# Tie-break ages carried as an extra row of the transposed one-hots, a third one-hot slot, and the last three groups' normalisation split between ScalarE and VectorE

A Trainium2 kernel in raw Bass, reviewed for correctness before it was run.

## The reference

~~~python
import numpy as np
import jax
import jax.numpy as jnp
def _softmax(x, axis=-1):
    return jax.nn.softmax(x, axis=axis)
def _gelu(x):
    return jax.nn.gelu(x, approximate=True)
def _silu(x):
    return jax.nn.silu(x)
def _sigmoid(x):
    return jax.nn.sigmoid(x)
def _layernorm(x, axis=-1, eps=1e-05):
    m = jnp.mean(x, axis=axis, keepdims=True)
    v = jnp.var(x, axis=axis, keepdims=True)
    return (x - m) / jnp.sqrt(v + eps)
def _scatter_add(tgt, idx, src, axis=0):
    return tgt.at[idx].add(src)
def _segment_sum(src, seg, n):
    return jax.ops.segment_sum(src, seg, n)
kernel_name = 'mk_gnn_resnorm_d1_gnn_r64_0eac73'
def setup_inputs(seed: int=0):
    np.random.seed(seed)
    _w = jnp.asarray
    def _rec_inputs():
        import jax
        import jax.numpy as jnp
        _gk = jax.random.key(seed)
        x = -0.000202 + 1 * jax.random.normal(jax.random.fold_in(_gk, 1), (100000, 128), jnp.float32)
        src = jax.random.randint(jax.random.fold_in(_gk, 2), (50000,), 0, 100000, jnp.int32)
        dst = jnp.minimum((100000 * jax.random.uniform(jax.random.fold_in(_gk, 3), (50000,)) ** 2.0).astype(jnp.int32), 99999)
        _o = jnp.argsort(dst, stable=True)
        src = src[_o]
        dst = dst[_o]
        return (x, src, dst)
    x, src, dst = _rec_inputs()
    def _L0_gnn_setup():
        import jax, jax.numpy as jnp
        import numpy as np
        N_NODES = 50000
        N_EDGES = 12500
        IN_CH = 128
        OUT_CH = 128
        key = jax.random.key(seed)
        k1, k2, k3, k4 = jax.random.split(key, 4)
        x = jax.random.normal(k1, (N_NODES, IN_CH), dtype=jnp.float32)
        edge_index = jax.random.randint(k2, (2, N_EDGES), 0, N_NODES, dtype=jnp.int64)
        W = jax.random.normal(k3, (OUT_CH, IN_CH), dtype=jnp.float32) / np.sqrt(IN_CH)
        b = jax.random.normal(k4, (OUT_CH,), dtype=jnp.float32) * 0.01
        agg_weight = jnp.ones((1,), dtype=jnp.float32)
        return {'x': x, 'edge_index': edge_index, 'W': W, 'b': b, 'agg_weight': agg_weight}
    _L0_gnn_all = _L0_gnn_setup()
    _L0_gnn_in = {k: v for k, v in _L0_gnn_all.items() if k in ('W', 'b', 'agg_weight')}
    del _L0_gnn_all
    return {'x': x, 'src': src, 'dst': dst, 'L0_gnn_W': _L0_gnn_in['W'], 'L0_gnn_b': _L0_gnn_in['b'], 'L0_gnn_agg_weight': _L0_gnn_in['agg_weight']}
def reference(x, src, dst, L0_gnn_W, L0_gnn_b, L0_gnn_agg_weight):
    import jax
    import jax.numpy as jnp
    def _L0_gnn_ref(x, edge_index, W, b, agg_weight):
        import jax, jax.numpy as jnp
        import numpy as np
        N_NODES = 50000
        N_EDGES = 12500
        IN_CH = 128
        OUT_CH = 128
        row, col = (edge_index[0], edge_index[1])
        messages = jnp.einsum('ei,oi->eo', x[col], W) + b
        out = jax.ops.segment_sum(messages * agg_weight, row, num_segments=x.shape[0])
        return out
    edge_index = jnp.stack([src, dst])
    x = _layernorm(x + _L0_gnn_ref(x, edge_index, L0_gnn_W, L0_gnn_b, L0_gnn_agg_weight), axis=-1)
    return x
_drawn_inputs = setup_inputs
def setup_inputs(seed=0):
    import zlib
    import numpy as np
    out = dict(_drawn_inputs(seed))
    spreads = {}
    factors = {'L0_gnn_b': 8.0}
    for name, (base, spread) in spreads.items():
        noise = np.random.default_rng([zlib.crc32(name.encode()), seed]).standard_normal(out[name].shape)
        drawn = base * np.exp(spread * noise) if base else spread * noise
        out[name] = jnp.asarray(drawn.astype(out[name].dtype))
    for name, factor in factors.items():
        out[name] = (out[name] * factor).astype(out[name].dtype)
    return out
~~~

## The kernel before

This version passed the check below.

Parts that the change does not touch are left out, as marked.

~~~python
import concourse.bass as bass
from concourse import mybir
from contextlib import ExitStack
def gnn_resnorm_kernel(nc, x, src, dst, W, b, agg_weight, hi_scratch, place_scratch, out, most=128):
    f32, i32 = mybir.dt.float32, mybir.dt.int32
    bf16, f16, f32r = mybir.dt.bfloat16, mybir.dt.float16, mybir.dt.float32r
    ALU, ACT, AX = mybir.AluOpType, mybir.ActivationFunctionType, mybir.AxisListType.X
    P = 128
    N, D = x.shape
    E = src.shape[0]
    GN = 4 * P
    G = N // GN
    PL = (N - G * GN) // 4
    GA = G + 1
    SPAN_G, LISTS = 8, 17
    SPAN_N = SPAN_G * GN
    SPAN_BITS = 12
    PERIODS = -(-GA // SPAN_G)
    TAIL = 144
    FIRST = [-(-SPAN_N * k // LISTS) for k in range(LISTS + 1)]
    NB = LISTS * (PERIODS - 1) + sum(FIRST[k] < (GA - (PERIODS - 1) * SPAN_G) * GN for k in range(LISTS))
    WIN = [(FIRST[k] - TAIL) % GN for k in range(LISTS)]
    WIDTH = [FIRST[k + 1] - FIRST[k] + TAIL for k in range(LISTS)]
    SW = max(WIDTH) + max(WIDTH) % 2
    TAIL_FROM = SPAN_N - LISTS * TAIL
    CLASS = [[k for k in range(LISTS) if max(FIRST[k] - TAIL, 0) // GN == u] for u in range(SPAN_G)]
    CLASS_OF = [next(u for u in range(SPAN_G) if k in CLASS[u]) for k in range(LISTS)]
    LAST_IN = [[k for k in range(LISTS) if (FIRST[k + 1] - 1) // GN == u] for u in range(SPAN_G)]
    PARTS = []
# ... lines 30 to 36 left out
    LO = 16
    LO_BITS = 4
    HI = 56
    NS = HI * LO // 2
    C = -(-E // P)
    BC = 16
    HC = BC // 2
    B = -(-C // BC)
    CA = B * BC
    KB = 4
    BY_PE = [11] * (B - 2) + [14, C - (B - 1) * BC]
    SCATTERS = C - sum(BY_PE)
    PAD = 1 << 17
    FULL = 1 << 30
    RING = 8
    R = 8
    RO = 4
    RX = 2
    XR = 1
    AHEAD = 8
    STORE_LAG = 7
    EPS = 1e-5
    assert NS > NB and 1 << SPAN_BITS == SPAN_N and 1 << LO_BITS == LO and CA <= KB * P and GN == 512 and NB <= 512 and N <= 1 << 17
    ctx = ExitStack()
    with ctx:
        def sb(name, shape, dt=f32):
            return ctx.enter_context(nc.sbuf_tensor(name, shape, dt))
        def sem(name):
            return ctx.enter_context(nc.semaphore(name))
        def at_least(eng, s, count):
            if not isinstance(count, int) or count > 0:
                eng.wait_ge(s, count)
        ones = sb("ones", [P, P])
        ident = sb("ident", [P, P])
        earlier = sb("earlier", [P, P])
        ident_bf = sb("ident_bf", [P, P], bf16)
        age_row = sb("age_row", [P, P], bf16)
        age_col = sb("age_col", [P, 4, P], bf16)
        row_no = sb("row_no", [P, 1], i32)
        first_row = sb("first_row", [P, 1])
        second_row = sb("second_row", [P, 1])
        first_part = sb("first_part", [P, 1])
        second_part = sb("second_part", [P, 1])
        row_gap = sb("row_gap", [P, 1])
        half_step = sb("half_step", [P, 1])
        iota_nb = sb("iota_nb", [P, NB], f16)
        iota_win = sb("iota_win", [P, 2 * GN], f16)
        iota_hi = sb("iota_hi", [P, HI, 2], bf16)
        part = sb("part", [P, 1])
        part_half = sb("part_half", [P, 1])
        upper_half = sb("upper_half", [P, 1])
# ... lines 88 to 143 left out
        with ExitStack() as sorting:
            def sort_sb(name, shape, dt):
                return sorting.enter_context(nc.sbuf_tensor(name, shape, dt))
            oh_lo = sort_sb("oh_lo", [P, B, BC // 2, LO, 2], bf16)
            oh_hi = sort_sb("oh_hi", [P, B, BC // 2, HI, 2], bf16)
            hi_row = sort_sb("hi_row", [P, 2, HC * P], bf16)
            oh_hiT = sort_sb("oh_hiT", [P, 2, HC * P], bf16)
            same_hi = sort_sb("same_hi", [P, 4, 4, P], bf16)
            oh_t = sort_sb("oh_t", [P, RING, NB], bf16)
            oh_s1 = sort_sb("oh_s1", [P, RING, P], bf16)
            oh_s2 = sort_sb("oh_s2", [P, RING, P], bf16)
        h = sb("h", [P, R, 4, D])
        y = sb("y", [P, R, 4, D])
# ... lines 157 to 182 left out
        bank = [ctx.enter_context(nc.psum_tensor(f"bank{i}", [P, 512], f32)) for i in range(8)]
        TABLES = bank[0:2]
        PREFIX = bank[2:4]
        SORT = bank[4:6]
        SAME = bank[6:8]
        AGG, OUT, DEG = bank[0:2], bank[2:4] + bank[6:8], bank[4:6]
# ... lines 189 to 211 left out
        s_mxT = sem("s_mxT")
        s_over = sem("s_over")
        s_ratio = sem("s_ratio")
        s_decoded = sem("s_decoded")
        s_hrow = [sem(f"s_hrow{i}") for i in range(2)]
        s_hiT = sem("s_hiT")
        s_prefix = sem("s_prefix")
        s_bnow = sem("s_bnow")
        s_same = sem("s_same")
        s_samec = sem("s_samec")
        s_q = sem("s_q")
        s_own = sem("s_own")
        s_place_at = sem("s_place_at")
# ... lines 225 to 248 left out
        s_out = sem("s_out")
        s_h = sem("s_h")
        s_stats = sem("s_stats")
        s_std = sem("s_std")
        s_rstd = sem("s_rstd")
        s_y = sem("s_y")
        z_seed = sem("z_seed")
        z_init = sem("z_init")
        z_xg = sem("z_xg")
        z_hg = sem("z_hg")
        z_pT = sem("z_pT")
        z_xgT = sem("z_xgT")
        z_msg_ps = sem("z_msg_ps")
# ... lines 262 to 283 left out
        def hi_of(k, i):
            return oh_hi[:, k, i // 2, :, i % 2]
        def lo_of(k, i):
            return oh_lo[:, k, i // 2, :, i % 2]
        def before_tile(k, i):
            return sum(BY_PE[:k]) + i
        def rounds(stages, first=0):
            for i in range(first, GA + max(lag for _, lag in stages)):
                for stage, lag in stages:
                    g = i - lag
                    if 0 <= g < GA:
                        stage(g, g % R, g // R, g // SPAN_G, g // SPAN_G % RX, g // SPAN_G // RX)
        assert STORE_LAG < R and R % SPAN_G == 0 and AHEAD < RX * SPAN_G and max(WIDTH) <= GN
        block = ctx.enter_context(nc.Block())
        @block.sync
        def _(sp):
            sp.wait_ge(s_fill, 2)
            full = E // (P * P)
            r = (E - full * P * P) // P
# ... lines 303 to 310 left out
            sp.dma_start(w_sb[:], W).then_inc(s_w, 16)
            sp.dma_start(b_bc[:], b.rearrange("(o d) -> o d", o=1).broadcast_to([P, D])).then_inc(s_w, 16)
            sp.dma_start(aw[:], agg_weight.rearrange("(o d) -> o d", o=1).broadcast_to([P, 1])).then_inc(s_w, 16)
            sp.wait_ge(s_hi_rows, 1)
            sp.dma_start(hi_scratch.rearrange("(k r p) -> r k p", r=P, p=P), hi_rows[:]).then_inc(s_scratch, 16)
            sp.wait_ge(s_scratch, 16)
            def load_rows(k):
                at_least(sp, s_hiT, k - 1)
                for half in range(2):
                    first = (2 * k + half) * (HC * P)
                    sp.dma_start(hi_row[half * 64:half * 64 + 64, k % 2], hi_scratch[first:first + HC * P].rearrange(
                        "(o n) -> o n", o=1).broadcast_to([64, HC * P])).then_inc(s_hrow[k % 2], 16)
            load_rows(0)
            load_rows(1)
            blank = place_scratch[0:P * NB].rearrange("(p t) w -> p (t w)", p=P)
            sp.wait_ge(s_blank, 1)
            sp.dma_start(blank, scattered[:].rearrange("p t w -> p (t w)")).then_inc(s_blanked, 16)
            sp.wait_ge(s_excess, 1)
            sp.dma_start(excess_row[:].rearrange("o (h c) -> o h c", h=HI), excess[:]).then_inc(s_excess_row, 16)
            sp.wait_ge(s_spill, 1)
            sp.dma_start(spilled[:], spill_row[:, 0:NS].rearrange("o (h c) -> o h c", h=HI)).then_inc(s_spilled, 16)
            for k in range(2, B):
                load_rows(k)
            def load(g, u, n, period, m, mn):
                at_least(sp, s_h, g - R + 1)
                if g == G:
                    sp.dma_start(xt[0:PL, u], x[G * GN:N, :].rearrange("(p j) d -> p j d", j=4)).then_inc(s_x[u], 16)
                else:
                    sp.dma_start(xt[:, u], x[bass.ds(g * GN, GN), :].rearrange("(p j) d -> p j d", j=4)
# ... lines 340 to 357 left out
                    pass_group(g, out[bass.ds(g * GN, GN), :].rearrange("(p j) d -> p j d", j=4), P)
                pass_group(G, out[G * GN:N, :].rearrange("(p j) d -> p j d", j=4), PL)
                sp.wait_ge(z_store, G * 16 + 32)
            with sp.Else():
                sp.wait_ge(s_place, C - SCATTERS)
                def store(g, u, n, period, m, mn):
                    sp.wait_ge(s_y, 4 * g + 4)
                    if g == G:
                        sp.dma_start(out[G * GN:N, :].rearrange("(p j) d -> p j d", j=4), y[0:PL, u]).then_inc(s_st[u], 16)
                    else:
                        sp.dma_start(out[bass.ds(g * GN, GN), :].rearrange("(p j) d -> p j d", j=4), y[:, u]
                                     ).then_inc(s_st[u], 16)
                rounds([(load, 0), (store, STORE_LAG)], STORE_LAG)
                for u in range(R):
                    sp.wait_ge(s_st[u], 16 * len(range(u, GA, R)))
        @block.gpsimd
        def _(pool):
            nc.gpsimd.memset(src_rows, PAD).then_inc(s_fill, 1)
            nc.gpsimd.memset(dst_rows, PAD).then_inc(s_fill, 1)
            nc.gpsimd.memset(ones[:], 1.0).then_inc(s_made, 1)
            nc.gpsimd.memset(scattered[:], 0.0).then_inc(s_blank, 1)
            nc.gpsimd.iota(iota_hi[:], [[1, HI], [0, 2]], base=0, channel_multiplier=0,
                           allow_small_or_imprecise_dtypes=True).then_inc(s_const, 1)
            nc.gpsimd.iota(part[:], [[0, 1]], base=0, channel_multiplier=1,
                           allow_small_or_imprecise_dtypes=True).then_inc(s_const, 1)
            pool.wait_ge(s_made, 1)
            nc.gpsimd.affine_select(out=ident[:], in_=ones[:], compare_op=ALU.is_equal, fill=0.0, base=0,
                                    pattern=[[-1, P]], channel_multiplier=1).then_inc(s_const, 1)
            nc.gpsimd.affine_select(out=earlier[:], in_=ones[:], compare_op=ALU.is_gt, fill=0.0, base=0,
                                    pattern=[[-1, P]], channel_multiplier=1).then_inc(s_const, 1)
            nc.gpsimd.memset(half_step[:], -float(P)).then_inc(s_const, 1)
            nc.gpsimd.iota(iota_nb[:], [[1, NB]], base=0, channel_multiplier=0,
                           allow_small_or_imprecise_dtypes=True).then_inc(s_const, 1)
            nc.gpsimd.iota(iota_win[:].rearrange("p (a n) -> p a n", a=2), [[0, 2], [1, GN]], base=0, channel_multiplier=0,
                           allow_small_or_imprecise_dtypes=True).then_inc(s_const, 1)
            nc.gpsimd.memset(eps[:], EPS).then_inc(s_const, 1)
            nc.gpsimd.memset(guard[:], float(P)).then_inc(s_made, 1)
            pool.wait_ge(s_made, 2)
            nc.gpsimd.affine_select(out=guard[:], in_=guard[:], compare_op=ALU.is_equal, fill=0.0, base=-2 * NB,
                                    pattern=[[1, LO]], channel_multiplier=LO).then_inc(s_const, 1)
            nc.gpsimd.memset(ones_deg[:], 1.0).then_inc(s_const, 1)
            nc.gpsimd.memset(zero_row[:], 0.0).then_inc(s_const, 1)
            nc.gpsimd.memset(origin[:], 0.0).then_inc(s_const, 1)
            nc.gpsimd.memset(before_now[:], 0.0).then_inc(s_const, 1)
            pool.wait_ge(s_const, 13)
            pool.wait_ge(s_cvt, 6)
            nc.gpsimd.tensor_copy(src_idx[:], src_col[:]).then_inc(z_init, 1)
            nc.gpsimd.tensor_copy(dst_idx[:], dst_col[:]).then_inc(z_init, 1)
            pool.wait_ge(s_blanked, 16)
            for k in range(B - 1):
                pool.wait_ge(s_row, k + 1)
                pool.nop(nofuse=True)
                for i in range(BY_PE[k], BC):
                    nc.gpsimd.indirect_dma_start(
                        out=place_scratch, out_offset=bass.IndirectOffsetOnAxis(ap=place_row[:, k, i:i + 1], axis=0),
                        in_=word_col[:, k * BC + i], in_offset=None).then_inc(s_scatter, 16)
            pool.wait_ge(s_over, 1)
            flag = pool.value_load(over[0:1, 0:1], min_val=0, max_val=1)
            last_node = pool.to_reg(N - 1)
            with pool.If(flag):
                pool.wait_ge(s_place, C - SCATTERS)
                nc.gpsimd.memset(xg1[:], 0.0).then_inc(z_init, 1)
                nc.gpsimd.memset(hg[:], 0.0).then_inc(z_init, 1)
                pool.wait_ge(z_seed, 16)
                pool.wait_ge(z_init, 4)
                with pool.Fori(0, C) as c:
                    pool.wait_ge(z_now, 2 * c + 2)
                    pool.nop(nofuse=True)
                    nc.gpsimd.indirect_dma_start(
                        out=xg1[:], out_offset=None, in_=x, in_offset=bass.IndirectOffsetOnAxis(ap=now_dst[:], axis=0),
                        bounds_check=last_node, oob_is_err=False).then_inc(z_xg, 16)
                    nc.gpsimd.indirect_dma_start(
                        out=hg[:], out_offset=None, in_=out, in_offset=bass.IndirectOffsetOnAxis(ap=now_src[:], axis=0),
# ... lines 431 to 462 left out
        def _(pe):
# ... lines 464 to 486 left out
            pe.wait_ge(s_rows, 6)
            turn_rows(bank[6], turn[:, 3])
            turn_rows(bank[1], turn[:, 4])
            pe.wait_ge(s_zero, 1)
            pe.wait_ge(s_cvt, 6)
            def count(k, q, place_some):
                hot = lambda i: oh_hiT[:, q, i % HC * P:(i % HC + 1) * P]
                before = lambda i: before_now[:, q, i // HC, i % HC * LO:(i % HC + 1) * LO]
                def counted(half):
                    return PREFIX[q][half * 64:half * 64 + HI, 0:(HC + 1) * LO]
                def prefix():
                    at_least(pe, s_bnow, 2 * (k - 1))
                    for i in range(HC):
# ... lines 500 to 505 left out
                def carry(half):
# ... lines 507 to 515 left out
                    nc.tensor.matmul(counted(half).rearrange("h (c l) -> h c l", l=LO), where,
                                     carried.unsqueeze(1).broadcast_to([P, HC + 1, LO]),
                                     start=False, stop=True, skip_group_check=True).then_inc(s_prefix, 1)
                tiles_of = lambda c: range(c % 2 * HC + c // 2 * 4, c % 2 * HC + c // 2 * 4 + 4)
                def same(c):
                    for both in (c, c + 1):
                        at_least(pe, s_samec, k * 4 + (both - 1))
                        strip = slice(both % 2 * 64, both % 2 * 64 + 32)
                        nc.tensor.matmul(SAME[both % 2][:], age_row[strip], age_col[strip].rearrange("p c e -> p (c e)"),
                                         start=True, stop=False, skip_group_check=True)
                    for j in range(4):
                        for both in (c, c + 1):
                            i = tiles_of(both)[j]
                            rows = slice(both % 2 * 64, both % 2 * 64 + 64)
                            last = nc.tensor.matmul(SAME[both % 2][:, j * P:(j + 1) * P], hot(i)[rows], hot(i)[rows],
                                                    start=False, stop=True, skip_group_check=True)
                            if j == 3:
                                last.then_inc(s_same, 1)
                def add(c):
                    pe.wait_ge(s_samec, k * 4 + (c + 1))
                    for j, i in enumerate(tiles_of(c)):
                        ranks = SORT[q][:, i * LO:(i + 1) * LO]
                        nc.tensor.matmul(ranks, hot(i), before(i), start=True, stop=False, skip_group_check=True)
                        last = nc.tensor.matmul(ranks, same_hi[:, c, j], lo_of(k, i), start=False, stop=True,
                                                skip_group_check=True)
                    return last
                if k:
                    prefix()
                    carry(0)
                pe.wait_ge(s_hiT, k + 1)
                same(0)
                if k == 0:
                    prefix()
                    carry(0)
                    pe.wait_ge(s_mx, 1)
                    nc.tensor.matmul(SORT[1][:, 0:HI], most_wide[:], ident[0:HI, 0:HI], start=True, stop=True).then_inc(s_mxT, 1)
                place_some(*part_of(k, 0))
                carry(1)
# ... lines 554 to 561 left out
                add(2)
                add(3).then_inc(s_q, 1)
                place_some(*part_of(k, 2))
            def place(k, q, lo, hi):
# ... lines 566 to 570 left out
                        last = nc.tensor.matmul(TABLES[w][:, 0:NB], hot, oh_t[:, no % RING], start=(no == 0),
                                                stop=False, skip_group_check=True)
                    last.then_inc(s_place, 1)
            lagging(count, place)
            pe.wait_ge(s_samec, 4 * B)
            for _ in range(64):
                nc.tensor.matmul(SAME[0][:], ident_bf[:], age_col[:].rearrange("p c e -> p (c e)"),
                                 start=True, stop=True, skip_group_check=True)
            pe.wait_ge(s_over, 1)
            flag = pe.value_load(over[0:1, 0:1], min_val=0, max_val=1)
            with pe.If(flag):
                pe.wait_ge(s_decoded, 1)
                with pe.Fori(0, C) as c:
                    pe.wait_ge(z_xg, 16 * c + 16)
                    nc.tensor.transpose(pT, xg1[:], ident[:]).then_inc(z_pT, 1)
                    pe.wait_ge(z_xgT, 2 * c + 2)
                    nc.tensor.matmul(pR, ones[:], diag[:], start=True, stop=True)
                    nc.tensor.matmul(pM, xgT[:], wT[:], start=True, stop=True).then_inc(z_msg_ps, 1)
                    pe.wait_ge(z_msg, c + 1)
                    pe.wait_ge(z_eq, c + 1)
                    nc.tensor.matmul(pC, eq[:], msg[:], start=True, stop=True).then_inc(z_comb, 1)
            with pe.Else():
                pe.wait_ge(s_decoded, 1)
# ... lines 594 to 597 left out
                def aggregate(g, u, n, period, m, mn):
                    last_group = g == GA - 1
                    q = u % 2
                    pe.wait_ge(s_lower, min(g + 2, GA) if u % SPAN_G == SPAN_G - 1 else g + 1)
                    if u % SPAN_G < SPAN_G - 1:
                        pe.wait_ge(s_sel, min(NB, LISTS * period + sum(len(c) for c in CLASS[:u % SPAN_G + 1])))
                    elif last_group:
                        pe.wait_ge(s_sel, LISTS * period + LISTS)
# ... lines 606 to 644 left out
        def _(dve):
# ... lines 646 to 650 left out
            V = nc.vector
            LSR, LSL, AND, OR, XOR = (ALU.logical_shift_right, ALU.logical_shift_left, ALU.bitwise_and,
# ... lines 653 to 664 left out
            after(V.tensor_scalar(e1, e1, float(TAIL_FROM), None, ALU.is_ge))
            V.scalar_tensor_tensor(turn[:, 2], e2, 2.0, e1, ALU.mult, ALU.add).then_inc(s_rows, 1)
            V.tensor_copy(hi_rows[:], e0).then_inc(s_hi_rows, 1)
            dve.wait_ge(s_cols, 2)
            V.tensor_copy(hi_col[:], bank[1][:]).then_inc(s_hilo, 1)
            dve.wait_ge(s_cols, 3)
            V.tensor_copy(lo_col[:], bank[2][:]).then_inc(s_hilo, 1)
            dve.wait_ge(s_hilo, 2)
            dve.wait_ge(s_const, 13)
            for k in range(B):
                cols = slice(k * BC, (k + 1) * BC)
                pairs = lambda column, width: column[:, cols].rearrange("p (c two) -> p c two", two=2).unsqueeze(2).broadcast_to(
                    [P, BC // 2, width, 2])
                digits = lambda width: iota_hi[:, 0:width].unsqueeze(1).broadcast_to([P, BC // 2, width, 2])
                V.tensor_tensor(oh_lo[:, k], pairs(lo_col, LO), digits(LO), ALU.is_equal)
                V.tensor_tensor(oh_hi[:, k], pairs(hi_col, HI), digits(HI), ALU.is_equal).then_inc(s_ohk, 1)
            def first_hots(k):
                dve.wait_ge(s_hrow[k], 32)
                V.tensor_scalar(oh_hiT[:, k], hi_row[:, k], part_half[:], None, ALU.is_equal).then_inc(s_hiT, 1)
            dve.wait_ge(s_dst, 48)
            V.tensor_scalar(e2, dst_rows, 4, 16, LSR, LSL)
            V.tensor_scalar(upper_half[:], part[:], 64.0, -64.0, ALU.is_ge, ALU.mult)
            dve.wait_ge(s_hist, 1)
            after(V.tensor_tensor(counts[:], SORT[0][0:HI, 0:LO], guard[:], ALU.add))
            heads, tails = (counts[:].rearrange("h (c two) -> h c two", two=2)[:, :, i] for i in range(2))
            V.scalar_tensor_tensor(excess[:], heads, -float(P), tails, ALU.add, ALU.add).then_inc(s_excess, 1)
            V.tensor_scalar(word1[:], e2, FULL, None, OR).then_inc(s_rows, 1)
            V.tensor_scalar(chunk, bucket, SPAN_BITS, None, LSR)
# ... lines 693 to 695 left out
            after(V.tensor_scalar(e0, e0, FULL, None, OR))
            V.tensor_tensor(word2[:], e0, e1, OR).then_inc(s_rows, 1)
            V.tensor_copy(turn[:, 3], src_rows).then_inc(s_rows, 1)
            V.tensor_copy(turn[:, 4], dst_rows).then_inc(s_rows, 1)
            V.tensor_copy(ident_bf[:], ident[:])
            V.tensor_tensor(part_half[:], part[:], upper_half[:], ALU.add)
            after(V.tensor_scalar(row_no[:], part[:], 1.0, None, ALU.mult))
            after(V.tensor_scalar(row_no[:], row_no[:], 31, None, AND))
            after(V.tensor_copy(first_row[:], row_no[:]))
            after(V.tensor_scalar(second_row[:], first_row[:], 1.0, None, ALU.is_equal))
            after(V.tensor_scalar(first_row[:], first_row[:], 0.0, None, ALU.is_equal))
            V.tensor_scalar(first_part[:], first_row[:], -1.0 / P, None, ALU.mult)
            V.tensor_scalar(second_part[:], second_row[:], 1.0 / P, None, ALU.mult)
            after(V.tensor_tensor(row_gap[:], first_row[:], second_row[:], ALU.subtract))
            V.tensor_scalar(age_row[:], iota_nb[:, 0:P], first_part[:], second_row[:], ALU.mult, ALU.add)
            V.tensor_scalar(age_col[:], iota_nb[:, 0:P].unsqueeze(1).broadcast_to([P, 4, P]), second_part[:], row_gap[:],
                            ALU.mult, ALU.add).then_inc(s_zero, 1)
            after(V.memset(spill_row[:, 0:1], 0.0))
            dve.wait_ge(s_excess_row, 16)
            V.tensor_tensor_scan(spill_row[:, 1:NS + 1], excess_row[:], zero_row[:], 0.0, ALU.add, ALU.max
                                 ).then_inc(s_spill, 1)
            first_hots(0)
            first_hots(1)
            early = 4 * BC
            dve.wait_ge(s_cvt, 4)
            after(V.reciprocal(ratio_col[:, 0:early], w1_col[:, 0:early]))
            V.tensor_tensor(ratio_col[:, 0:early], w2_col[:, 0:early], ratio_col[:, 0:early], ALU.mult).then_inc(s_ratio, 1)
            dve.wait_ge(s_spilled, 16)
            origins = origin[0:HI].rearrange("h (c two) -> h c two", two=2)
            V.tensor_copy(origins[:, :, 0], spilled[:]).then_inc(s_origin, 1)
            V.tensor_tensor(origins[:, :, 1], spilled[:], heads, ALU.add).then_inc(s_origin, 1)
            after(V.tensor_tensor(head_end[:], spilled[:], heads, ALU.add))
            after(V.tensor_reduce(most_hi[:], head_end[:], AX, ALU.max))
            V.tensor_scalar(most_wide[:], ones[0:HI], most_hi[:], None, ALU.mult).then_inc(s_mx, 1)
            after(V.tensor_scalar(baw[:], b_bc[:], aw[:], None, ALU.mult))
            after(V.tensor_copy(b_parts[:, 0], baw[:]))
# ... lines 732 to 737 left out
            after(V.tensor_reduce(b_row[:, 1:2], picks(1), AX, ALU.add))
            after(V.tensor_reduce(b_row[:, 2:3], picks(2), AX, ALU.add))
            after(V.tensor_scalar(b_acc[:], b_parts[:, 0], b_row[:, 0:1], None, ALU.mult))
            after(V.scalar_tensor_tensor(b_res[:], b_parts[:, 1], b_row[:, 1:2], b_acc[:], ALU.mult, ALU.add))
            after(V.scalar_tensor_tensor(b3[:], b_parts[:, 2], b_row[:, 2:3], b_res[:], ALU.mult, ALU.add))
            def rank(k, q, hots_some):
                if k > 1:
                    dve.wait_ge(s_hrow[q], 32 * (k // 2) + 32)
                    dve.wait_ge(s_q, k - 1)
                    V.tensor_scalar(oh_hiT[:, q], hi_row[:, q], part_half[:], None, ALU.is_equal).then_inc(s_hiT, 1)
                hots_some(0, BY_PE[k - 1] if k else 0)
                if k == 1:
                    after(V.reciprocal(ratio_col[:, early:], w1_col[:, early:]))
                    V.tensor_tensor(ratio_col[:, early:], w2_col[:, early:], ratio_col[:, early:], ALU.mult
                                    ).then_inc(s_ratio, 1)
                dve.wait_ge(s_q, k + 1)
                V.tensor_tensor(own[:].rearrange("p (c two) l -> p c two l", two=2),
                                SORT[q][:, 0:BC * LO].rearrange("p (c two l) -> p c two l", two=2, l=LO),
                                oh_lo[:, k].rearrange("p c l two -> p c two l"), ALU.mult).then_inc(s_own, 1)
                dve.wait_ge(s_own, k + 1)
                V.tensor_reduce(place_at[:], own[:], AX, ALU.add).then_inc(s_place_at, 1)
                dve.wait_ge(s_place_at, k + 1)
                V.tensor_scalar(beyond[:], place_at[:], float(P), float(P), ALU.is_ge, ALU.mult).then_inc(s_beyond, 1)
                V.scalar_tensor_tensor(t_now[:, q], place_at[:], float(P), t_col[:, k * BC:(k + 1) * BC], ALU.is_ge, ALU.add
                                       ).then_inc(s_slot, 1)
# ... lines 763 to 765 left out
                if k == 0:
                    dve.wait_ge(s_mxT, 1)
                    after(V.tensor_reduce(most_all[:], SORT[1][:, 0:HI], AX, ALU.max))
                    V.tensor_scalar(over[:], most_all[:], float(most), None, ALU.is_gt).then_inc(s_over, 1)
                if k < B - 1:
                    dve.wait_ge(s_slot, 2 * k + 2)
# ... lines 772 to 853 left out
            with dve.Else():
                after(decode_nodes(others))
                def select(g, u, n, period, m, mn):
# ... lines 857 to 863 left out
                    for k in mine:
                        V.tensor_scalar(sel[:, m % XR, k, 0:WIDTH[k]], iota_win[:, WIN[k]:WIN[k] + WIDTH[k]],
                                        table[:, period * LISTS + k, 1:2], None, ALU.is_equal).then_inc(s_sel, 1)
                    dve.wait_ge(s_upper, g + 1)
                    V.tensor_tensor(xl[:, m % XR, lists], rest[:, m % XR, lists], middle[:, m % XR, lists, :, 1], ALU.subtract).then_inc(s_lower, 1)
                def add_x(g, u, n, period, m, mn):
                    dve.wait_ge(s_out, g + 1)
                    dve.wait_ge(s_x[u], 16 * n + 16)
                    at_least(dve, s_y, 4 * g - 4 * R + 4)
                    V.tensor_tensor(h[:, u].rearrange("p j d -> p (j d)"), OUT[u % RO][:],
                                    xt[:, u].rearrange("p j d -> p (j d)"), ALU.add).then_inc(s_h, 1)
                def moments(g, u, n, period, m, mn):
                    dve.wait_ge(s_h, g + 1)
# ... lines 877 to 879 left out
                def invert(g, u, n, period, m, mn):
                    if u % 2:
                        dve.wait_ge(s_std, g // 2 + 1)
                        V.reciprocal(rstd[:, u - 1:u + 1], std[:, u - 1:u + 1]).then_inc(s_rstd, 1)
                def recentre(g, u, n, period, m, mn):
                    if u % 2:
                        dve.wait_ge(s_rstd, g // 2 * 2 + 1)
                        V.scalar_tensor_tensor(shift[:, u - 1:u + 1], stats[:, u - 1:u + 1, :, 1], -1.0, rstd[:, u - 1:u + 1],
                                               ALU.mult, ALU.mult).then_inc(s_rstd, 1)
                def one(stage, g):
                    if 0 <= g < GA:
                        stage(g, g % R, g // R, g // SPAN_G, g // SPAN_G % RX, g // SPAN_G // RX)
                lead = lambda g: min(6, 4 + g // 4)
                for g in range(lead(0)):
                    one(select, g)
                for g in range(GA + 1):
                    one(add_x, g)
                    for ahead in range(g + lead(g), g + 1 + lead(g + 1)):
                        one(select, ahead)
                    one(moments, g)
                    one(invert, g - 1)
                    one(recentre, g - 1)
        @block.scalar
        def _(act):
            act.wait_ge(s_made, 1)
            nc.scalar.activation(xg[:].rearrange("p r k d -> p (r k) d"), ones[:].unsqueeze(1).broadcast_to([P, RX * LISTS, D]),
                                 ACT.Copy, scale=0.0).then_inc(s_clean, 1)
            act.wait_ge(s_cols, 1)
            nc.scalar.activation(wT[:], bank[7][:, 0:P], ACT.Copy, scale=aw[:]).then_inc(s_cvt, 1)
            for turned_back, (column, turned) in enumerate(((w1_col, bank[3]), (w2_col, bank[2]), (t_col[:], bank[0]),
                                                            (src_col[:], bank[6]), (dst_col[:], bank[1]))):
                act.wait_ge(s_cols, 4 + turned_back)
                nc.scalar.copy(column, turned[:]).then_inc(s_cvt, 1)
            def clip(k, q, scale_some):
                def before(half):
                    rows = slice(half * 64, half * 64 + HI)
                    act.wait_ge(s_prefix, 2 * k + half + 1)
                    at_least(act, s_q, k - 1)
                    nc.scalar.copy(before_now[rows, q, half], PREFIX[q][rows, 0:(HC + 1) * LO]).then_inc(s_bnow, 1)
                def same(c):
                    act.wait_ge(s_same, k * 4 + (c + 1))
                    nc.scalar.activation(same_hi[:, c].rearrange("p j e -> p (j e)"), SAME[c % 2][:], ACT.Sigmoid,
                                         bias=half_step[:], scale=float(2 * P * P)).then_inc(s_samec, 1)
                before(0)
                scale_some(*part_of(k, 0))
                same(0)
                same(1)
                before(1)
                scale_some(*part_of(k, 1))
# ... lines 929 to 931 left out
            def second_word(k, q, lo, hi):
                act.wait_ge(s_ratio, 1 if k < 4 else 2)
                for i in range(lo, hi):
                    no = before_tile(k, i)
# ... lines 936 to 949 left out
            with act.Else():
# ... lines 951 to 957 left out
                def spread_of(g, u, n, period, m, mn):
                    if u % 2:
                        act.wait_ge(s_stats, 2 * g + 2)
                        nc.scalar.activation(std[:, u - 1:u + 1], stats[:, u - 1:u + 1, :, 2], ACT.Sqrt, bias=eps[:],
                                             scale=1.0 / D).then_inc(s_std, 1)
                def normalise(g, u, n, period, m, mn):
                    act.wait_ge(s_rstd, g // 2 * 2 + 2)
                    at_least(act, s_st[u], 16 * n)
                    for j in range(4):
                        nc.scalar.activation(y[:, u, j], h[:, u, j], ACT.Identity, bias=shift[:, u, j:j + 1],
                                             scale=rstd[:, u, j:j + 1]).then_inc(s_y, 1)
                rounds([(keep_sums, 0), (spread_of, 3), (normalise, 5)])
_INS = ['x', 'src', 'dst', 'L0_gnn_W', 'L0_gnn_b', 'L0_gnn_agg_weight']
def kernel(**inputs):
    import numpy as _np
# ... lines 973 to 977 left out
    for name in _INS:
        a = _np.ascontiguousarray(inputs[name])
        arrays[f"in_{name}"] = a
        args.append(nc.dram_tensor(f"in_{name}", a.shape, _mybir.dt.from_np(a.dtype), kind="ExternalInput").ap())
    slots = 4 * 128 * 128
    args.append(nc.dram_tensor("hi_scratch", (slots,), _mybir.dt.bfloat16, kind="Internal").ap())
    args.append(nc.dram_tensor("place_scratch", (128 * (441 + 400), 2), _mybir.dt.float32, kind="Internal").ap())
    args.append(nc.dram_tensor("out_0", inputs['x'].shape, _mybir.dt.float32, kind="ExternalOutput").ap())
# ... lines 986 to 989 left out
~~~

## The change

The mask of "same bucket and earlier edge" used to need an extra K=32 age matmul per PSUM bank. The change puts an age row into the unused partitions 56 and 120 of `oh_hiT` by DMA, so that one K=64 matmul yields both bucket equality and an age product, which a steep Sigmoid with a per-partition bias turns into the mask. `oh_hiT` gains a third slot so that VectorE builds the next block's one-hots one block earlier and the DMA stays off the critical path. At the tail, VectorE normalises two of the four rows of each of the last three groups beside ScalarE, which shortens the drain.

~~~diff
--- before.py
+++ after.py
@@ -48,16 +48,20 @@
     SCATTERS = C - sum(BY_PE)
     PAD = 1 << 17
     FULL = 1 << 30
     RING = 8
+    HOTS = 3
+    SHARP = float(1 << 17)
     R = 8
     RO = 4
     RX = 2
     XR = 1
     AHEAD = 8
+    SHARED = 3
+    HALF = 2
     STORE_LAG = 7
     EPS = 1e-5
-    assert NS > NB and 1 << SPAN_BITS == SPAN_N and 1 << LO_BITS == LO and CA <= KB * P and GN == 512 and NB <= 512 and N <= 1 << 17
+    assert HI < 64 and HC == 8 and NS > NB and 1 << SPAN_BITS == SPAN_N and 1 << LO_BITS == LO and CA <= KB * P and GN == 512 and NB <= 512 and N <= 1 << 17
     ctx = ExitStack()
     with ctx:
         def sb(name, shape, dt=f32):
             return ctx.enter_context(nc.sbuf_tensor(name, shape, dt))
@@ -69,17 +73,12 @@
         ones = sb("ones", [P, P])
         ident = sb("ident", [P, P])
         earlier = sb("earlier", [P, P])
         ident_bf = sb("ident_bf", [P, P], bf16)
-        age_row = sb("age_row", [P, P], bf16)
-        age_col = sb("age_col", [P, 4, P], bf16)
-        row_no = sb("row_no", [P, 1], i32)
-        first_row = sb("first_row", [P, 1])
-        second_row = sb("second_row", [P, 1])
-        first_part = sb("first_part", [P, 1])
-        second_part = sb("second_part", [P, 1])
-        row_gap = sb("row_gap", [P, 1])
-        half_step = sb("half_step", [P, 1])
+        ages = sb("ages", [P, 8, P], bf16)
+        age_of = sb("age_of", [P, 1])
+        age_square = sb("age_square", [P, 1])
+        age_bar = sb("age_bar", [P, 1])
         iota_nb = sb("iota_nb", [P, NB], f16)
         iota_win = sb("iota_win", [P, 2 * GN], f16)
         iota_hi = sb("iota_hi", [P, HI, 2], bf16)
         part = sb("part", [P, 1])
@@ -146,9 +145,9 @@
                 return sorting.enter_context(nc.sbuf_tensor(name, shape, dt))
             oh_lo = sort_sb("oh_lo", [P, B, BC // 2, LO, 2], bf16)
             oh_hi = sort_sb("oh_hi", [P, B, BC // 2, HI, 2], bf16)
             hi_row = sort_sb("hi_row", [P, 2, HC * P], bf16)
-            oh_hiT = sort_sb("oh_hiT", [P, 2, HC * P], bf16)
+            oh_hiT = sort_sb("oh_hiT", [P, HOTS, HC * P], bf16)
             same_hi = sort_sb("same_hi", [P, 4, 4, P], bf16)
             oh_t = sort_sb("oh_t", [P, RING, NB], bf16)
             oh_s1 = sort_sb("oh_s1", [P, RING, P], bf16)
             oh_s2 = sort_sb("oh_s2", [P, RING, P], bf16)
@@ -214,8 +213,9 @@
         s_ratio = sem("s_ratio")
         s_decoded = sem("s_decoded")
         s_hrow = [sem(f"s_hrow{i}") for i in range(2)]
         s_hiT = sem("s_hiT")
+        s_ages = [sem(f"s_ages{i}") for i in range(HOTS)]
         s_prefix = sem("s_prefix")
         s_bnow = sem("s_bnow")
         s_same = sem("s_same")
         s_samec = sem("s_samec")
@@ -251,8 +251,9 @@
         s_stats = sem("s_stats")
         s_std = sem("s_std")
         s_rstd = sem("s_rstd")
         s_y = sem("s_y")
+        s_y_dve = sem("s_y_dve")
         z_seed = sem("z_seed")
         z_init = sem("z_init")
         z_xg = sem("z_xg")
         z_hg = sem("z_hg")
@@ -286,15 +287,17 @@
         def lo_of(k, i):
             return oh_lo[:, k, i // 2, :, i % 2]
         def before_tile(k, i):
             return sum(BY_PE[:k]) + i
+        def normalised(g):
+            return 4 * g - HALF * max(0, g - (GA - SHARED))
         def rounds(stages, first=0):
             for i in range(first, GA + max(lag for _, lag in stages)):
                 for stage, lag in stages:
                     g = i - lag
                     if 0 <= g < GA:
                         stage(g, g % R, g // R, g // SPAN_G, g // SPAN_G % RX, g // SPAN_G // RX)
-        assert STORE_LAG < R and R % SPAN_G == 0 and AHEAD < RX * SPAN_G and max(WIDTH) <= GN
+        assert SHARED == 3 and GA % 2 == 0 and STORE_LAG < R and R % SPAN_G == 0 and AHEAD < RX * SPAN_G and max(WIDTH) <= GN
         block = ctx.enter_context(nc.Block())
         @block.sync
         def _(sp):
             sp.wait_ge(s_fill, 2)
@@ -319,8 +322,12 @@
                 for half in range(2):
                     first = (2 * k + half) * (HC * P)
                     sp.dma_start(hi_row[half * 64:half * 64 + 64, k % 2], hi_scratch[first:first + HC * P].rearrange(
                         "(o n) -> o n", o=1).broadcast_to([64, HC * P])).then_inc(s_hrow[k % 2], 16)
+            def load_ages(k):
+                sp.wait_ge(s_hiT, k + 1)
+                sp.dma_start(oh_hiT[HI:HI + 65:64, k % HOTS], ages[HI:HI + 65:64].rearrange("p c e -> p (c e)")
+                             ).then_inc(s_ages[k % HOTS], 16)
             load_rows(0)
             load_rows(1)
             blank = place_scratch[0:P * NB].rearrange("(p t) w -> p (t w)", p=P)
             sp.wait_ge(s_blank, 1)
@@ -328,10 +335,16 @@
             sp.wait_ge(s_excess, 1)
             sp.dma_start(excess_row[:].rearrange("o (h c) -> o h c", h=HI), excess[:]).then_inc(s_excess_row, 16)
             sp.wait_ge(s_spill, 1)
             sp.dma_start(spilled[:], spill_row[:, 0:NS].rearrange("o (h c) -> o h c", h=HI)).then_inc(s_spilled, 16)
+            sp.wait_ge(s_zero, 1)
+            load_rows(2)
+            load_ages(0)
+            load_ages(1)
             for k in range(2, B):
-                load_rows(k)
+                if k < B - 1:
+                    load_rows(k + 1)
+                load_ages(k)
             def load(g, u, n, period, m, mn):
                 at_least(sp, s_h, g - R + 1)
                 if g == G:
                     sp.dma_start(xt[0:PL, u], x[G * GN:N, :].rearrange("(p j) d -> p j d", j=4)).then_inc(s_x[u], 16)
@@ -360,9 +373,11 @@
                 sp.wait_ge(z_store, G * 16 + 32)
             with sp.Else():
                 sp.wait_ge(s_place, C - SCATTERS)
                 def store(g, u, n, period, m, mn):
-                    sp.wait_ge(s_y, 4 * g + 4)
+                    sp.wait_ge(s_y, normalised(g + 1))
+                    if g >= GA - SHARED:
+                        sp.wait_ge(s_y_dve, HALF * (g - (GA - SHARED) + 1))
                     if g == G:
                         sp.dma_start(out[G * GN:N, :].rearrange("(p j) d -> p j d", j=4), y[0:PL, u]).then_inc(s_st[u], 16)
                     else:
                         sp.dma_start(out[bass.ds(g * GN, GN), :].rearrange("(p j) d -> p j d", j=4), y[:, u]
@@ -384,9 +399,8 @@
             nc.gpsimd.affine_select(out=ident[:], in_=ones[:], compare_op=ALU.is_equal, fill=0.0, base=0,
                                     pattern=[[-1, P]], channel_multiplier=1).then_inc(s_const, 1)
             nc.gpsimd.affine_select(out=earlier[:], in_=ones[:], compare_op=ALU.is_gt, fill=0.0, base=0,
                                     pattern=[[-1, P]], channel_multiplier=1).then_inc(s_const, 1)
-            nc.gpsimd.memset(half_step[:], -float(P)).then_inc(s_const, 1)
             nc.gpsimd.iota(iota_nb[:], [[1, NB]], base=0, channel_multiplier=0,
                            allow_small_or_imprecise_dtypes=True).then_inc(s_const, 1)
             nc.gpsimd.iota(iota_win[:].rearrange("p (a n) -> p a n", a=2), [[0, 2], [1, GN]], base=0, channel_multiplier=0,
                            allow_small_or_imprecise_dtypes=True).then_inc(s_const, 1)
@@ -398,9 +412,9 @@
             nc.gpsimd.memset(ones_deg[:], 1.0).then_inc(s_const, 1)
             nc.gpsimd.memset(zero_row[:], 0.0).then_inc(s_const, 1)
             nc.gpsimd.memset(origin[:], 0.0).then_inc(s_const, 1)
             nc.gpsimd.memset(before_now[:], 0.0).then_inc(s_const, 1)
-            pool.wait_ge(s_const, 13)
+            pool.wait_ge(s_const, 12)
             pool.wait_ge(s_cvt, 6)
             nc.gpsimd.tensor_copy(src_idx[:], src_col[:]).then_inc(z_init, 1)
             nc.gpsimd.tensor_copy(dst_idx[:], dst_col[:]).then_inc(z_init, 1)
             pool.wait_ge(s_blanked, 16)
@@ -489,9 +503,9 @@
             turn_rows(bank[1], turn[:, 4])
             pe.wait_ge(s_zero, 1)
             pe.wait_ge(s_cvt, 6)
             def count(k, q, place_some):
-                hot = lambda i: oh_hiT[:, q, i % HC * P:(i % HC + 1) * P]
+                hot = lambda i: oh_hiT[:, k % HOTS, i % HC * P:(i % HC + 1) * P]
                 before = lambda i: before_now[:, q, i // HC, i % HC * LO:(i % HC + 1) * LO]
                 def counted(half):
                     return PREFIX[q][half * 64:half * 64 + HI, 0:(HC + 1) * LO]
                 def prefix():
@@ -519,17 +533,14 @@
                 tiles_of = lambda c: range(c % 2 * HC + c // 2 * 4, c % 2 * HC + c // 2 * 4 + 4)
                 def same(c):
                     for both in (c, c + 1):
                         at_least(pe, s_samec, k * 4 + (both - 1))
-                        strip = slice(both % 2 * 64, both % 2 * 64 + 32)
-                        nc.tensor.matmul(SAME[both % 2][:], age_row[strip], age_col[strip].rearrange("p c e -> p (c e)"),
-                                         start=True, stop=False, skip_group_check=True)
                     for j in range(4):
                         for both in (c, c + 1):
                             i = tiles_of(both)[j]
                             rows = slice(both % 2 * 64, both % 2 * 64 + 64)
                             last = nc.tensor.matmul(SAME[both % 2][:, j * P:(j + 1) * P], hot(i)[rows], hot(i)[rows],
-                                                    start=False, stop=True, skip_group_check=True)
+                                                    start=True, stop=True, skip_group_check=True)
                             if j == 3:
                                 last.then_inc(s_same, 1)
                 def add(c):
                     pe.wait_ge(s_samec, k * 4 + (c + 1))
@@ -541,9 +552,9 @@
                     return last
                 if k:
                     prefix()
                     carry(0)
-                pe.wait_ge(s_hiT, k + 1)
+                pe.wait_ge(s_ages[k % HOTS], 16 * (k // HOTS) + 16)
                 same(0)
                 if k == 0:
                     prefix()
                     carry(0)
@@ -573,9 +584,9 @@
                     last.then_inc(s_place, 1)
             lagging(count, place)
             pe.wait_ge(s_samec, 4 * B)
             for _ in range(64):
-                nc.tensor.matmul(SAME[0][:], ident_bf[:], age_col[:].rearrange("p c e -> p (c e)"),
+                nc.tensor.matmul(SAME[0][:], ident_bf[:], ages[:, 0:4].rearrange("p c e -> p (c e)"),
                                  start=True, stop=True, skip_group_check=True)
             pe.wait_ge(s_over, 1)
             flag = pe.value_load(over[0:1, 0:1], min_val=0, max_val=1)
             with pe.If(flag):
@@ -669,19 +680,20 @@
             V.tensor_copy(hi_col[:], bank[1][:]).then_inc(s_hilo, 1)
             dve.wait_ge(s_cols, 3)
             V.tensor_copy(lo_col[:], bank[2][:]).then_inc(s_hilo, 1)
             dve.wait_ge(s_hilo, 2)
-            dve.wait_ge(s_const, 13)
+            dve.wait_ge(s_const, 12)
             for k in range(B):
                 cols = slice(k * BC, (k + 1) * BC)
                 pairs = lambda column, width: column[:, cols].rearrange("p (c two) -> p c two", two=2).unsqueeze(2).broadcast_to(
                     [P, BC // 2, width, 2])
                 digits = lambda width: iota_hi[:, 0:width].unsqueeze(1).broadcast_to([P, BC // 2, width, 2])
                 V.tensor_tensor(oh_lo[:, k], pairs(lo_col, LO), digits(LO), ALU.is_equal)
                 V.tensor_tensor(oh_hi[:, k], pairs(hi_col, HI), digits(HI), ALU.is_equal).then_inc(s_ohk, 1)
-            def first_hots(k):
-                dve.wait_ge(s_hrow[k], 32)
-                V.tensor_scalar(oh_hiT[:, k], hi_row[:, k], part_half[:], None, ALU.is_equal).then_inc(s_hiT, 1)
+            def hots(k):
+                dve.wait_ge(s_hrow[k % 2], 32 * (k // 2) + 32)
+                at_least(dve, s_q, k - HOTS + 1)
+                V.tensor_scalar(oh_hiT[:, k % HOTS], hi_row[:, k % 2], part_half[:], None, ALU.is_equal).then_inc(s_hiT, 1)
             dve.wait_ge(s_dst, 48)
             V.tensor_scalar(e2, dst_rows, 4, 16, LSR, LSL)
             V.tensor_scalar(upper_half[:], part[:], 64.0, -64.0, ALU.is_ge, ALU.mult)
             dve.wait_ge(s_hist, 1)
@@ -698,25 +710,18 @@
             V.tensor_copy(turn[:, 3], src_rows).then_inc(s_rows, 1)
             V.tensor_copy(turn[:, 4], dst_rows).then_inc(s_rows, 1)
             V.tensor_copy(ident_bf[:], ident[:])
             V.tensor_tensor(part_half[:], part[:], upper_half[:], ALU.add)
-            after(V.tensor_scalar(row_no[:], part[:], 1.0, None, ALU.mult))
-            after(V.tensor_scalar(row_no[:], row_no[:], 31, None, AND))
-            after(V.tensor_copy(first_row[:], row_no[:]))
-            after(V.tensor_scalar(second_row[:], first_row[:], 1.0, None, ALU.is_equal))
-            after(V.tensor_scalar(first_row[:], first_row[:], 0.0, None, ALU.is_equal))
-            V.tensor_scalar(first_part[:], first_row[:], -1.0 / P, None, ALU.mult)
-            V.tensor_scalar(second_part[:], second_row[:], 1.0 / P, None, ALU.mult)
-            after(V.tensor_tensor(row_gap[:], first_row[:], second_row[:], ALU.subtract))
-            V.tensor_scalar(age_row[:], iota_nb[:, 0:P], first_part[:], second_row[:], ALU.mult, ALU.add)
-            V.tensor_scalar(age_col[:], iota_nb[:, 0:P].unsqueeze(1).broadcast_to([P, 4, P]), second_part[:], row_gap[:],
-                            ALU.mult, ALU.add).then_inc(s_zero, 1)
+            V.tensor_scalar(ages[:], iota_nb[:, 0:P].unsqueeze(1).broadcast_to([P, HC, P]), 0.5 / P, 0.5, ALU.mult, ALU.add)
+            after(V.tensor_scalar(age_of[:], part[:], 0.5 / P, 0.5, ALU.mult, ALU.add))
+            after(V.scalar_tensor_tensor(age_square[:], age_of[:], 0.25 / P, age_of[:], ALU.add, ALU.mult))
+            V.tensor_scalar(age_bar[:], age_square[:], -SHARP, -SHARP, ALU.mult, ALU.add).then_inc(s_zero, 1)
             after(V.memset(spill_row[:, 0:1], 0.0))
             dve.wait_ge(s_excess_row, 16)
             V.tensor_tensor_scan(spill_row[:, 1:NS + 1], excess_row[:], zero_row[:], 0.0, ALU.add, ALU.max
                                  ).then_inc(s_spill, 1)
-            first_hots(0)
-            first_hots(1)
+            hots(0)
+            hots(1)
             early = 4 * BC
             dve.wait_ge(s_cvt, 4)
             after(V.reciprocal(ratio_col[:, 0:early], w1_col[:, 0:early]))
             V.tensor_tensor(ratio_col[:, 0:early], w2_col[:, 0:early], ratio_col[:, 0:early], ALU.mult).then_inc(s_ratio, 1)
@@ -740,12 +745,10 @@
             after(V.tensor_scalar(b_acc[:], b_parts[:, 0], b_row[:, 0:1], None, ALU.mult))
             after(V.scalar_tensor_tensor(b_res[:], b_parts[:, 1], b_row[:, 1:2], b_acc[:], ALU.mult, ALU.add))
             after(V.scalar_tensor_tensor(b3[:], b_parts[:, 2], b_row[:, 2:3], b_res[:], ALU.mult, ALU.add))
             def rank(k, q, hots_some):
-                if k > 1:
-                    dve.wait_ge(s_hrow[q], 32 * (k // 2) + 32)
-                    dve.wait_ge(s_q, k - 1)
-                    V.tensor_scalar(oh_hiT[:, q], hi_row[:, q], part_half[:], None, ALU.is_equal).then_inc(s_hiT, 1)
+                if 1 <= k < B - 1:
+                    hots(k + 1)
                 hots_some(0, BY_PE[k - 1] if k else 0)
                 if k == 1:
                     after(V.reciprocal(ratio_col[:, early:], w1_col[:, early:]))
                     V.tensor_tensor(ratio_col[:, early:], w2_col[:, early:], ratio_col[:, early:], ALU.mult
@@ -885,8 +888,15 @@
                     if u % 2:
                         dve.wait_ge(s_rstd, g // 2 * 2 + 1)
                         V.scalar_tensor_tensor(shift[:, u - 1:u + 1], stats[:, u - 1:u + 1, :, 1], -1.0, rstd[:, u - 1:u + 1],
                                                ALU.mult, ALU.mult).then_inc(s_rstd, 1)
+                def normalise_rest(g):
+                    u, n = g % R, g // R
+                    dve.wait_ge(s_rstd, g // 2 * 2 + 2)
+                    dve.wait_ge(s_st[u], 16 * n)
+                    for j in range(4 - HALF, 4):
+                        V.tensor_scalar(y[:, u, j], h[:, u, j], rstd[:, u, j:j + 1], shift[:, u, j:j + 1], ALU.mult, ALU.add
+                                        ).then_inc(s_y_dve, 1)
                 def one(stage, g):
                     if 0 <= g < GA:
                         stage(g, g % R, g // R, g // SPAN_G, g // SPAN_G % RX, g // SPAN_G // RX)
                 lead = lambda g: min(6, 4 + g // 4)
@@ -896,10 +906,14 @@
                     one(add_x, g)
                     for ahead in range(g + lead(g), g + 1 + lead(g + 1)):
                         one(select, ahead)
                     one(moments, g)
+                    if g == GA - 1:
+                        normalise_rest(g - 2)
                     one(invert, g - 1)
                     one(recentre, g - 1)
+                for g in range(GA - 2, GA):
+                    normalise_rest(g)
         @block.scalar
         def _(act):
             act.wait_ge(s_made, 1)
             nc.scalar.activation(xg[:].rearrange("p r k d -> p (r k) d"), ones[:].unsqueeze(1).broadcast_to([P, RX * LISTS, D]),
@@ -918,9 +932,9 @@
                     nc.scalar.copy(before_now[rows, q, half], PREFIX[q][rows, 0:(HC + 1) * LO]).then_inc(s_bnow, 1)
                 def same(c):
                     act.wait_ge(s_same, k * 4 + (c + 1))
                     nc.scalar.activation(same_hi[:, c].rearrange("p j e -> p (j e)"), SAME[c % 2][:], ACT.Sigmoid,
-                                         bias=half_step[:], scale=float(2 * P * P)).then_inc(s_samec, 1)
+                                         bias=age_bar[:], scale=SHARP).then_inc(s_samec, 1)
                 before(0)
                 scale_some(*part_of(k, 0))
                 same(0)
                 same(1)
@@ -962,9 +976,9 @@
                                              scale=1.0 / D).then_inc(s_std, 1)
                 def normalise(g, u, n, period, m, mn):
                     act.wait_ge(s_rstd, g // 2 * 2 + 2)
                     at_least(act, s_st[u], 16 * n)
-                    for j in range(4):
+                    for j in range(4 if g < GA - SHARED else 4 - HALF):
                         nc.scalar.activation(y[:, u, j], h[:, u, j], ACT.Identity, bias=shift[:, u, j:j + 1],
                                              scale=rstd[:, u, j:j + 1]).then_inc(s_y, 1)
                 rounds([(keep_sums, 0), (spread_of, 3), (normalise, 5)])
 _INS = ['x', 'src', 'dst', 'L0_gnn_W', 'L0_gnn_b', 'L0_gnn_agg_weight']
~~~

## The check

The check is the build for the chip, then a run in the instruction-level simulator with its race detector on. The run must end, and the outputs must be finite and agree with the reference within bounds. The ways it can end:

A. it passes
B. a data race: two accesses to the same memory (SBUF, PSUM or DRAM) that nothing orders, a PSUM bank conflict among them
C. a semaphore race: a wait that different increments can meet, or an increment or clear that is not ordered with a wait and can change what the wait sees
D. deadlock or hang: instructions wait on each other for ever, whether the build finds the cycle, the simulator stops, or the run times out
E. NaN or inf turns up in an output or on the way
F. wrong values: finite, but they differ from the reference by more than the check allows
G. a read of memory that was never written or still holds another tile's data, or an access out of bounds
H. the build refuses the kernel: no space, an operand or instruction that the hardware rules do not allow, or a check of the builder such as low-precision accumulation
I. the chip stops the program with an error

## The review, before the run

Constants: C=391, B=25, HC=8, HI=56, GA=196, R=8, so the shared groups are 193, 194 and 195.

**`oh_hiT` slots.** VectorE writes all 128 partitions in `hots(k)` and increments `s_hiT`. SP waits `s_hiT >= k + 1`, then the DMA writes partitions 56 and 120. PE waits `s_ages[k % HOTS] >= 16 * (k // HOTS) + 16`. PE's dropped `s_hiT` wait is therefore implied.
- Reuse: `at_least(dve, s_q, k - HOTS + 1)` means `count(k-3)` has finished. That count had itself waited for the age DMA of k-3, so both the WAR and the WAW are ordered.
- Only one DMA is in flight per `s_ages` entry, because `load_ages(k+3)` follows `hots(k+3)`, which follows `count(k)`.

**`hi_row`.** `load_rows(k)` waits `s_hiT >= k-1`, so `hots(k-2)` has read the buffer. `hots` waits 32*(k//2)+32, which matches two DMAs of 16. Loads run 0, 1, 2, then k+1 for k=2..23, 25 in all. Hots run 0, 1, then 2..24 from `rank(1)` to `rank(23)`.

**Deadlock in the sort.** VectorE signals `s_zero` before `s_spill`, and SP waits for them after issuing rows 0 and 1. `load_rows(3)` precedes `load_ages(2)`, and `hots(3)` needs only the former. No cycle appears.

**Other readers of the age rows.** `add` multiplies full `hot(i)` by `before(i)`. ScalarE writes only rows `half * 64:half * 64 + HI` of `before_now`, and Pool zeroes the rest. Rows 56 and 120 therefore contribute age*0. Rows 57–63 of each half stay zero, since bucket digits end at 55.

**PSUM.** Each 128-column piece of `SAME` is now one `start=True, stop=True` matmul. The Trainium skill's PSUM page says the first-matmul flag clears status bits over the bank, not data, so earlier pieces survive. The two halves use different banks, and the `s_samec` waits are unchanged.

**Numerics.** The age is (128+e)/256, eight significant bits, so it is exact in bf16. `age_square` is an integer over 2^17 and exact in fp32.
- The Sigmoid argument is 2^17*(same − 1 + age(e)*(f−e−0.5)/256).
- For the same bucket it is at least +128 when f>e and at most −128 otherwise.
- For different buckets the age term is at most about 0.247, so the argument stays below −98000.
- The mask is exactly 0 or 1, the same margin of 128 as before.

**`s_const`.** Removing `half_step` leaves 12 increments: iota_hi, part, ident, earlier, iota_nb, iota_win, eps, guard, ones_deg, zero_row, origin, before_now. Both visible waits say 12. `age_bar` reaches ScalarE through `s_zero`, PE and `s_same`.

**Tail counts.** ScalarE increments `s_y` 193*4+3*2=778 times; `normalised(196)`=784−6=778, `normalised(193)`=772 and `normalised(194)`=774. `s_y_dve` reaches 2, 4, 6 in group order. The old wait in `add_x` peaks at 4*188=752, below the changed region.

**Tail order.** `normalise_rest(193)` runs after `moments(195)`. It needs `s_rstd >= 194`, reached in iteration 194. Groups 194 and 195 need 196, reached at g=196 by `invert(195)` and `recentre(195)`.
- `s_st[1..3] >= 384` means stores 185–187. SP issues these before load 195, which `add_x(195)` already needed, so there is no cycle.
- The y rows are disjoint (0–1 against 2–3), and the store waits on both engines.
- h*rstd+shift equals the Identity form.

**Aliasing.** The sort buffers grow by 2 KB per partition and are later overlaid. PE waits for the last age DMA before the final `s_place`, so main-phase writers gated on `s_place` stay ordered.

**Least trust.** `oh_hiT[HI:HI + 65:64, k % HOTS]` steps 64 partitions in dim 0 of a DMA. The SBUF page's one-row step rule is for compute engines; on the DMA side the skill warns about partition steps in later dims, and this one is in dim 0. Shapes match at [2, 1024]. Left-out lines could still hold a stale `s_const` wait of 13 or a second name `hots`; nothing shown indicates either.

Chances: A 0.86, B 0.03, C 0.01, D 0.02, E 0.01, F 0.02, G 0.01, H 0.04, I 0.00.

Forecast: A

## The result

The version passed the check. It also gave the right result on a Trainium2 chip.

## Why

The version passed the check and gave the right result on a Trainium2 chip. The variants below were not run; they are worked out from the code.

**Two writers per `oh_hiT` slot.** `hots(k)` on VectorE writes all 128 partitions. SP then overwrites partitions 56 and 120, after `sp.wait_ge(s_hiT, k + 1)`. The PE reads shown, in `same` and `add`, come after `pe.wait_ge(s_ages[k % HOTS], 16 * (k // HOTS) + 16)`, which implies the `s_hiT` wait it replaced. Reuse is closed by `at_least(dve, s_q, k - HOTS + 1)`: block k-3 has been counted, and counting it had itself waited for its age DMA.

Had `hot` kept the two-way index `q` while the writers used `k % HOTS`, PE would have read another block's one-hots or an unordered slot in every block where `k % 2` and `k % 3` differ, the first of them block 2.

**One semaphore per slot.** `load_ages(0)` and `load_ages(1)` may be in flight together, but on different entries of `s_ages`. `load_ages(k + 3)` needs `hots(k + 3)`, which needs `count(k)`, which waited for `load_ages(k)`. So no entry ever has two DMAs open. The Trainium skill's "DMA: Bandwidth & Descriptors" page says a wait can pass early when two DMAs in flight share a semaphore. A single shared `s_ages` would have exposed the code to that.

**PSUM flags.** The old age matmul opened the bank with `start=True`, and the one-hot products added to it. With that matmul gone, each 128-column piece is one `start=True, stop=True` matmul. Had `start=False` stayed, a piece could have added to the previous contents of its bank. Clearing bits over the whole bank does no harm here, since no piece accumulates and data already written stays.

**Age rows in the other matmul.** `add` uses all 128 rows of `hot(i)`. ScalarE writes only `slice(half * 64, half * 64 + HI)` of `before_now`, and `nc.gpsimd.memset(before_now[:], 0.0)` leaves rows 56 and 120 at zero. The ages are finite, so they add nothing. Copying 64 rows per half in ScalarE's `before` would have removed that zero.

**The mask.** Ages are (128+e)/256, exact in bf16. With scale and bias the Sigmoid argument is 2^17·(same − 1) + 512·age(e)·(f − e − 0.5), where e is the partition and f the column. All terms are integers small enough for fp32. Within one bucket the size is at least 128, with the sign of f > e. Across buckets it stays below −98,000. Without `0.25 / P` in `age_square`, the diagonal f = e would give an argument of 0 and a mask of 0.5.

**Tail counts.** ScalarE signals 193·4 + 3·2 = 778 times, and `normalised(196)` is 778. The old wait `4 * g + 4` would ask for 780 at group 194, more than is ever signalled, and hang. Without the wait on `s_y_dve`, the store could read rows 2 and 3 of `y` before VectorE wrote them.

**Tail order.** `normalise_rest(193)` needs `s_rstd >= 194`, which the pair 192/193 reached in loop trip g = 194; the call stands in trip 195. Groups 194 and 195 need 196, reached at g = 196, before the two final calls. The waits on `s_st[1..3]` ask for 384, which is stores 185 to 187. SP issues all three before load 195, so VectorE waits for nothing that waits for it.

**Not settled.** Lines left out hold other waits and the body of `carry`. That they fit the new count of 12 on `s_const` and the new rows rests on the pass and the chip run, not on code shown. Whether the change is faster is not shown.

## On a chip

A simulator pass leaves open the chip's real DMA completion order and ScalarE's real Sigmoid values at large arguments. Here the stated run on a Trainium2 chip gave the right result, which covers that run only. No timing is shown.

## The review in hindsight

The forecast was right. Two steps decided it. The first was the reuse chain for `oh_hiT`: "That count had itself waited for the age DMA of k-3, so both the WAR and the WAW are ordered". The second was the tail arithmetic: 778 increments against `normalised(196)`=778.

The place named for least trust, the DMA slice with step 64 in dim 0, built and ran. The skill's "SBUF — State Buffer" page states the one-row step rule for compute engines, and the review kept that rule apart from the DMA.

One small gap: "Rows 57–63 of each half stay zero, since bucket digits end at 55" was taken from `HI = 56`, not from a printed line that bounds the digits of padded edges. The old K=64 product used the same rows, so the change added no new exposure there. For the row that did change, the age DMA overwrites whatever the comparison left.

## What to carry to other kernels

When spare rows of an operand are given a new use, list every matmul that reads those rows, find the zero that cancels them in each one not meant to use them, and check that the rows hold finite values. When work is split between two engines, recompute the totals of each semaphore at the last trip and check that the consumer waits on both. When an accumulating matmul is removed, check who now opens the PSUM region. Where a wait does not take the total of the DMAs in flight on its semaphore, give each DMA slot its own semaphore, and show that the next DMA on it cannot start before the last one was waited for.
